# A change to a kernel

A Trainium2 kernel in raw Bass. Each change is traced through the code before it is run; then its result is given, and at the end why.

## The inputs

From the reference program:

~~~python
kernel_name = 'mk_flamingo_gated_d2_seqx_r4_b09ec0'
~~~

The reference program's inputs, by name, type and shape:

~~~text
x: float32 [32, 256, 256]
ctx_1024: float32 [32, 120, 256]
mask_BxS2_bf1: bool [32, 120]
g_xattn: float32 [2]
g_ffn: float32 [2]
L0_xattn_g_x: float32 [256]
L0_xattn_b_x: float32 [256]
L0_xattn_g_l: float32 [256]
L0_xattn_b_l: float32 [256]
L0_xattn_w_q: float32 [256, 512]
L0_xattn_w_kv: float32 [256, 1024]
L0_xattn_w_out: float32 [512, 256]
L0_xattn_g_o: float32 [256]
L0_xattn_b_o: float32 [256]
L0_ffn_Wr: float32 [256, 8]
L0_ffn_br: float32 [8]
L0_ffn_W1: float32 [8, 256, 1024]
L0_ffn_b1: float32 [8, 1024]
L0_ffn_W2: float32 [8, 1024, 256]
L0_ffn_b2: float32 [8, 256]
L1_xattn_Wq: float32 [256, 256]
L1_xattn_bq: float32 [256]
L1_xattn_Wk: float32 [256, 256]
L1_xattn_bk: float32 [256]
L1_xattn_Wv: float32 [256, 256]
L1_xattn_bv: float32 [256]
L1_xattn_Wo: float32 [256, 256]
L1_xattn_bo: float32 [256]
L1_ffn_Wr: float32 [256, 8]
L1_ffn_router_bias: float32 [8]
L1_ffn_Wg: float32 [4, 256, 128]
L1_ffn_Wu: float32 [4, 256, 128]
L1_ffn_Wd: float32 [4, 128, 256]
L1_ffn_conv_w: float32 [4, 1, 256]
L1_ffn_conv_b: float32 [256]
~~~

## The kernel

This version passes the check below. Parts that the changes do not touch are left out, as marked.

~~~python
from contextlib import ExitStack
import numpy as np
import concourse.bass as bass
from concourse import mybir
F32 = mybir.dt.float32
F32R = mybir.dt.float32r
BF16 = mybir.dt.bfloat16
U8 = mybir.dt.uint8
U16 = mybir.dt.uint16
U32 = mybir.dt.uint32
ALU = mybir.AluOpType
ACT = mybir.ActivationFunctionType
# ... lines 13 to 38 left out
def batches(eng, step, tail=1):
# ... lines 40 to 62 left out
def attend(nc, t, keep):
    ctx = ExitStack()
    with ctx:
# ... lines 66 to 122 left out
        rs1 = sb("a_rs1", [P, QT])
        stats2 = sb("a_stats2", [P, QT, 6])
        mv2 = sb("a_mv2", [P, QT, 2])
        var2 = sb("a_var2", [P, QT])
        nm2 = sb("a_nm2", [P, QT])
        rs2 = sb("a_rs2", [P, QT])
        sh2 = sb("a_sh2", [P, QT])
        x2h = sb("a_x2h", [P, 2, QT, D])
        rT = sb("a_rT", [P, KD, S])
        lg = sb("a_lg", [P, QT, E0])
        lmax = sb("a_lmax", [P, QT])
        le = sb("a_le", [P, QT, E0])
        lsum = sb("a_lsum", [P, QT])
        pr = sb("a_pr", [P, QT, E0])
        top = sb("a_top", [P, QT, E0])
        topi = sb("a_topi", [P, QT, E0], U32)
        topf = sb("a_topf", [P, QT, 2])
        oh = sb("a_oh", [P, QT, 2, E0])
        ohs = sb("a_ohs", [P, QT, E0], BF16)
        at_e = sb("a_at_e", [P, QT, 2, E0])
        pos = sb("a_pos", [P, QT, 2])
        at_b = sb("a_at_b", [P, QT, 2, E0])
        base = sb("a_base", [P, QT, 2])
        kept = sb("a_kept", [P, QT, 2])
        slot = sb("a_slot", [P, QT, 2])
        slot_s = sb("a_slot_s", [P, QT, 2])
        wsel = sb("a_wsel", [P, QT, 2])
        sidx = sb("a_sidx", [P, 2, QT * 2], U32)
        score = [pb(f"a_score{i}", [P, 512]) for i in range(3)]
        turned = pb("a_turned", [P, 2, 512])
        work = [pb(f"a_work{i}", [P, 512]) for i in range(2)]
        values = pb("a_values", [P, 512])
        SCORE_AT = ((0, 1), (2, 0), (1, 2), (0, 1), (2, 0), (1, 2), (0, 1), (0, 2))
        LOGITS_U, COUNTS_U = 1, 4
        logit_at = score[SCORE_AT[LOGITS_U][0]][:, 3 * P:3 * P + QT * E0]
        count_at = score[SCORE_AT[COUNTS_U][0]][:, 3 * P:3 * P + QT * E0]
        w_in = [sem(f"a_w_in{i}") for i in range(3)]
        first_in, small_in = sem("a_first_in"), sem("a_small_in")
        w_high, w_low = sem("a_w_high"), sem("a_w_low")
        const_ok = sem("a_const_ok")
        const_g = sem("a_const_g")
        waited = sem("a_waited")
        gate_ok = sem("a_gate_ok")
        zero_ok = sem("a_zero_ok")
        zeroed = sem("a_zeroed")
        xn_in = [sem(f"a_xn_in{i}") for i in range(2)]
        cn_in = [sem(f"a_cn_in{i}") for i in range(2)]
        xr_in = [sem(f"a_xr_in{i}") for i in range(2)]
        stats_ok, mv_ok, var_ok, rs_ok, xh_ok = (sem("a_" + s) for s in
                                                 ("stats_ok", "mv_ok", "var_ok", "rs_ok", "xh_ok"))
        xT_ok, cT_ok, kvx_ok, kvc_ok = (sem("a_" + s) for s in ("xT_ok", "cT_ok", "kvx_ok", "kvc_ok"))
        kvin_high, kvin_low = sem("a_kvin_high"), sem("a_kvin_low")
        proj_ok, proj_high, proj_low = (sem("a_" + s) for s in ("proj_ok", "proj_high", "proj_low"))
        mrow_ok, score_a, score_b, nmax_ok = (sem("a_" + s) for s in ("mrow_ok", "score_a", "score_b", "nmax_ok"))
        exp_ok, rden_ok, norm_ok = (sem("a_" + s) for s in ("exp_ok", "rden_ok", "norm_ok"))
        turned_ok, prob_high, prob_low = (sem("a_" + s) for s in ("turned_ok", "prob_high", "prob_low"))
        ctxv_ok, att_high, att_low = (sem("a_" + s) for s in ("ctxv_ok", "att_high", "att_low"))
        out_ok, stats1_ok, mv1_ok, var1_ok, rs1_ok = (sem("a_" + s) for s in
                                                      ("out_ok", "stats1_ok", "mv1_ok", "var1_ok", "rs1_ok"))
        y1_ok, xb_ok, x1_ok = (sem("a_" + s) for s in ("y1_ok", "xb_ok", "x1_ok"))
        x1_out = [sem(f"a_x1_out{i}") for i in range(2)]
        stats2_ok, mv2_ok, var2_ok, rs2_ok, x2h_ok = (sem("a_" + s) for s in
                                                      ("stats2_ok", "mv2_ok", "var2_ok", "rs2_ok", "x2h_ok"))
        rT_ok, rT_out, logit_ok, count_ok = (sem("a_" + s) for s in ("rT_ok", "rT_out", "logit_ok", "count_ok"))
        soft, le_ok, route = (sem("a_" + s) for s in ("soft", "le_ok", "route"))
        sent = keep["sent"]
        N_SOFT = 14
# ... lines 190 to 196 stand in the diff
        def projection(p, u, plane):
            kind, i = UNITS[u]
            bank = work[BANK[u]]
            if kind == "q":
                return bank[:].rearrange("p (m s) -> p m s", m=2), qT[:, p, plane, 2 * i:2 * i + 2], DH ** -0.5
            if kind == "k":
                return bank[:, 0:NKV], kT[:, p, plane, i], 1.0
            rows = C if i == 2 else P
            return (bank[0:rows].rearrange("p (m v d) -> p m v d", m=KI, v=2),
                    vo[0:rows, p, plane, i, :, 0:3:2], 1.0)
        def turned_at(a):
            return turned[:, a, 0:3 * P].rearrange("p (j q) -> p j q", j=3)
        def prob_at(m, i, plane, a):
            return prob2[:, m % 2, plane, a, :, i * P:(i + 1) * P]
        def known(b, lo, hi):
            return not isinstance(b, int) or lo <= b < hi
        ctx.callback(zero_semaphores, nc, sems)
        block = ctx.enter_context(nc.Block())
        def all_steps(eng, step):
            step(0, 0)
            step(1, 1)
            with eng.Fori(1, B // 2 - 1) as pair:
                step(pair * 2, 0)
                step(pair * 2 + 1, 1)
            for b in range(B - 2, B + 2):
                step(b, b % 2)
        def flags(b):
            return known(b, 0, B), known(b, 0, B - 1), known(b, 0, B - 2), known(b, 1, B + 1), known(b, 2, B + 2)
        @block.sync
        def _(eng):
            def load(b, p):
                at_least(eng, xh_ok, 3 * (b - 1))
                eng.dma_start(xn[:, p], t["x"][bass.ds(b, 1)].rearrange("o (k p) d -> p (o k) d", p=P)) \
                    .then_inc(xn_in[p], 16)
                eng.dma_start(cn[0:C, p], t["ctx"][bass.ds(b, 1)].rearrange("o c d -> c (o d)")) \
                    .then_inc(cn_in[p], 16)
            load(0, 0)
            eng.dma_start(ident[:], t["ident"]).then_inc(first_in, 16)
            for i, name in enumerate(("g_l", "b_l", "g_x", "b_x")):
                eng.dma_start(aff[:, i], t[name]).then_inc(first_in, 16)
            eng.dma_start(stage_q, t["w_q"].rearrange("(k p) n -> p k n", p=P)).then_inc(w_in[0], 16)
            eng.dma_start(stage_kv[:], t["w_kv"].rearrange("(k p) n -> p k n", p=P)).then_inc(w_in[1], 16)
            load(1, 1)
            small = [(tri[:].bitcast(U16), t["tri"]),
                     (firstrow[:].bitcast(U16), t["firstrow"]), (iota_e[:], t["iota_e"]), (slot0[:], t["slot0"]),
                     (mask_u8[:], t["mask"].partition_broadcast(P)),
                     (go[:], t["g_o"].partition_broadcast(P)), (bo[:], t["b_o"].partition_broadcast(P)),
                     (br[:], t["br"].partition_broadcast(P)),
                     (gate[:, 0:2], t["g_xattn"].partition_broadcast(P)),
                     (gate[:, 2:4], t["g_ffn"].partition_broadcast(P)),
                     (wr[:], t["Wr0"].rearrange("(k p) n -> p k n", p=P))]
            assert len(small) == N_SMALL
            for dst, src in small:
                eng.dma_start(dst, src).then_inc(small_in, 16)
            eng.dma_start(stage_o, t["w_out"].rearrange("(k p) n -> p k n", p=P)).then_inc(w_in[2], 16)
            eng.wait_ge(w_low, 2)
            for n in range(KD):
                eng.dma_start(stage_kv[:, n], t["W1"][0, n * P:(n + 1) * P]).then_inc(keep["w1_loaded"], 16)
            eng.wait_ge(zero_ok, 1)
            rows = P * 10
            with eng.Fori(0, E0 * SLOTS // rows) as n:
                eng.dma_start(t["slots"][bass.ts(n, rows)].rearrange("(p r t) d -> p r (t d)", p=P, t=2),
                              zeros.unsqueeze(1).to_broadcast([P, 5, 2 * D])) \
                    .then_inc(zeroed, 16)
            def step(b, p):
                at_least(eng, x1_ok, QT * (b - 1))
# ... lines 263 to 272 left out
            batches(eng, step)
            store(B - 1, 1)
            for p in range(2):
                eng.wait_ge(x1_out[p], 16 * (B // 2))
        @block.gpsimd
        def _(eng):
            nc.gpsimd.memset(zeros, 0.0).then_inc(zero_ok, 1)
            nc.gpsimd.memset(minus_half[:], -0.5).then_inc(const_g, 1)
            nc.gpsimd.memset(var[:], 1.0).then_inc(const_g, 1)
            nc.gpsimd.memset(nm[:], 0.0).then_inc(const_g, 1)
            eng.wait_ge(const_g, 3)
            def rsqrt(b, mean_var, mean_var_ok, n, v, v_ok, r, r_ok, scales, minus_mean=None, shift=None):
                per = len(scales) * (1 if shift is None else 2)
                of_r = 1 if shift is None else 2
                eng.wait_ge(mean_var_ok, n * (b + 1))
                by_itself(eng, waited)
                for lo, hi, rows, mul, add in scales:
                    nc.gpsimd.tensor_scalar(v[0:rows, lo:hi], mean_var[0:rows, lo:hi, 1], mul, add,
                                            ALU.mult, ALU.add).then_inc(v_ok, 1)
                    if shift is not None:
                        nc.gpsimd.tensor_scalar(minus_mean[0:rows, lo:hi], mean_var[0:rows, lo:hi, 0], -1.0, 0.0,
                                                ALU.mult, ALU.add).then_inc(v_ok, 1)
                eng.wait_ge(v_ok, per * (b + 1))
                nc.gpsimd.tensor_tensor(r[:], v[:], minus_half[:, 0:v.shape[1]], ALU.pow).then_inc(r_ok, 1)
                if shift is not None:
                    eng.wait_ge(r_ok, of_r * b + 1)
                    nc.gpsimd.tensor_tensor(shift[:], minus_mean[:], r[:], ALU.mult).then_inc(r_ok, 1)
            def norm0(b):
                at_least(eng, xh_ok, 3 * b)
                rsqrt(b, mv, mv_ok, 3, var, var_ok, rs, rs_ok,
                      ((0, 2, P, 1.0 + EPS, EPS * EPS), (2, 3, C, 1.0, EPS)), nm, sh)
            def normalise(b, u):
                eng.wait_ge(rden_ok, NG * b + u + 1)
                nc.gpsimd.tensor_tensor(prob[:, u % 2], prob[:, u % 2],
                                        rden[:, u % 2].unsqueeze(2).to_broadcast([P, 2, NKV]), ALU.mult) \
                    .then_inc(norm_ok, 1)
            def residual(b, p):
                eng.wait_ge(xr_in[p], 16 * (b // 2 + 1))
                at_least(eng, x1_ok, QT * b)
                nc.gpsimd.tensor_tensor(xb[:], xr[:, p], bo[:].unsqueeze(1).to_broadcast([P, QT, D]),
                                        ALU.add).then_inc(xb_ok, 1)
            def norm1(b):
                at_least(eng, x1_ok, QT * b)
                rsqrt(b, mv1, mv1_ok, QT, var1, var1_ok, rs1, rs1_ok, ((0, QT, P, 1.0, EPS),))
            def norm2(b):
                at_least(eng, x2h_ok, QT * b)
                rsqrt(b, mv2, mv2_ok, QT, var2, var2_ok, rs2, rs2_ok, ((0, QT, P, 1.0, EPS),), nm2, sh2)
            def dispatch(b, p, n):
                if n == 0:
                    eng.wait_ge(route, N_ROUTE * (b + 1))
                    eng.wait_ge(x2h_ok, QT * (b + 1))
                    by_itself(eng, waited)
                nc.gpsimd.indirect_dma_start(
                    out=t["slots"], out_offset=bass.IndirectOffsetOnAxis(ap=sidx[:, p, n:n + 1], axis=0),
                    in_=x2h[:, p, n // 2], in_offset=None, bounds_check=E0 * SLOTS - 1,
                    oob_is_err=False).then_inc(sent[p], 16)
            norm0(0)
            norm0(1)
            eng.wait_ge(zeroed, 16 * (E0 * SLOTS // (P * 10)))
            eng.wait_ge(const_ok, N_CONST)
            def step(b, p):
                has_b, has_n, has_t, has_r, has_s = flags(b)
                n, q, r, s = b + 1, 1 - p, b - 1, b - 2
                for u in range(NG):
                    if u == 0 and has_r:
                        normalise(r, NG - 1)
                    if u > 0 and has_b:
# ... lines 340 to 350 stand in the diff
                    if u == 7 and has_s:
                        for k in (1, 2, 3):
                            dispatch(s, p, k)
            all_steps(eng, step)
            for p in range(2):
                eng.wait_ge(sent[p], 16 * 2 * QT * (B // 2))
        @block.scalar
        def _(eng):
            eng.wait_ge(w_in[0], 16)
            nc.scalar.activation(wq[:, 0], stage_q, ACT.Copy).then_inc(w_high, 1)
            eng.wait_ge(w_in[1], 16)
            nc.scalar.activation(wkv[:, 0], stage_kv[:], ACT.Copy).then_inc(w_high, 1)
            eng.wait_ge(first_in, 16 * N_FIRST)
            def standardise(b, p):
                eng.wait_ge(rs_ok, 2 * (b + 1))
                at_least(eng, xT_ok, b)
                at_least(eng, cT_ok, b)
                for k in range(QT):
                    nc.scalar.activation(xh[:, k], xn[:, p, k], ACT.Identity, scale=rs[:, k:k + 1],
                                         bias=sh[:, k:k + 1]).then_inc(xh_ok, 1)
                nc.scalar.activation(xh[0:C, 2], cn[0:C, p], ACT.Identity, scale=rs[0:C, 2:3],
                                     bias=sh[0:C, 2:3]).then_inc(xh_ok, 1)
            def affine_x(b):
                eng.wait_ge(xT_ok, b + 1)
                at_least(eng, kvin_low, 2 * b - 1)
                for k in range(KD):
                    nc.scalar.activation(kvin[:, k, C:NKV], work[0][:, k * S:(k + 1) * S], ACT.Identity,
                                         bias=aff[:, 1, k:k + 1], scale=aff[:, 0, k:k + 1]).then_inc(kvx_ok, 1)
            def affine_c(b):
                eng.wait_ge(cT_ok, b + 1)
                at_least(eng, kvin_low, 2 * b)
                for k in range(KD):
                    nc.scalar.activation(kvin[:, k, 0:C], values[:, k * C:(k + 1) * C], ACT.Identity,
                                         bias=aff[:, 3, k:k + 1], scale=aff[:, 2, k:k + 1]).then_inc(kvc_ok, 1)
            def kvin_higher(b, p, part):
                lo, hi, made = ((C, NKV, kvx_ok), (0, C, kvc_ok))[part]
                eng.wait_ge(made, KD * (b + 1))
                at_least(eng, proj_ok, NU * (b - 1))
                nc.scalar.activation(kvin2[:, p, 0, :, lo:hi], kvin[:, :, lo:hi], ACT.Copy).then_inc(kvin_high, 1)
            def high(b, p, u):
                eng.wait_ge(proj_ok, NU * b + u + 1)
                src, dst, scale = projection(p, u, 0)
                if u in (unit("k", 0), unit("q", 1)):
                    at_least(eng, score_a, NG * (b - 1))
                    at_least(eng, score_b, NG * (b - 1))
                if u == unit("v", 2):
                    at_least(eng, ctxv_ok, KI * (b - 1))
                nc.scalar.activation(dst, src, ACT.Copy, scale=scale).then_inc(proj_high, 1)
            def exps(b, u):
                at_least(eng, turned_ok, 2 * (NG * b + u - 1))
                for a in range(2):
                    eng.wait_ge(nmax_ok, 2 * (NG * b + u) + a + 1)
                    nc.scalar.activation(prob[:, u % 2, a], score[SCORE_AT[u][a]][:, 0:NKV], ACT.Exp,
                                         bias=nmax[:, u % 2, a:a + 1],
                                         accum_out=den[:, u % 2, a:a + 1]).then_inc(exp_ok, 1)
            def turned_high(b, u):
                m, i = u // 2, u % 2
                if i == 0:
                    at_least(eng, ctxv_ok, KI * b + m - 1)
                for a in range(2):
                    eng.wait_ge(turned_ok, 2 * (NG * b + u) + a + 1)
                    nc.scalar.activation(prob_at(m, i, 0, a), turned_at(a), ACT.Copy).then_inc(prob_high, 1)
            def att_higher(b, m):
                eng.wait_ge(ctxv_ok, KI * b + m + 1)
                at_least(eng, out_ok, b)
                nc.scalar.activation(att2[:, 0, m], values[:, 0:S], ACT.Copy).then_inc(att_high, 1)
            def x1_standardise(b, p):
# ... lines 418 to 448 left out
            def step(b, p):
                has_b, has_n, has_t, has_r, has_s = flags(b)
                n, q, r, s = b + 1, 1 - p, b - 1, b - 2
                for u in range(NG):
                    if u == 0 and has_b:
# ... lines 454 to 456 left out
                    if u == 1 and has_r:
                        att_higher(r, 2)
                    if u == 2 and has_n:
# ... lines 460 to 462 left out
                    if u == 3 and has_r:
                        att_higher(r, 3)
                    if u == 5 and has_b:
                        att_higher(b, 0)
                    if u == 6 and has_n:
                        high(n, q, unit("q", 1))
                    if u == 7 and has_t:
                        affine_x(b + 2)
                    if u == 7 and has_b:
                        att_higher(b, 1)
                    if u < 2:
                        if has_r:
                            turned_high(r, NG - 2 + u)
                    elif has_b:
                        turned_high(b, u - 2)
                    if u == 0 and has_b:
                        high(b, p, unit("v", 2))
                    if u == 1 and has_b:
                        high(b, p, unit("v", 0))
                    if u == 2 and has_b:
                        high(b, p, unit("v", 1))
                    if has_n and u in (4, 5, 6):
                        high(n, q, unit("k", u - 4))
                    if u == 7 and has_n:
                        high(n, q, unit("q", 0))
                    if has_b:
                        exps(b, u)
                    if u == 0 and has_n:
                        kvin_higher(n, q, 0)
                    if u == 2 and has_n:
                        kvin_higher(n, q, 1)
                    if u == 5 and has_t:
                        standardise(b + 2, p)
                    if u == 6 and has_r:
# ... lines 497 to 499 left out
        def _(eng):
# ... lines 501 to 516 left out
            def lower(b, p, u):
                eng.wait_ge(proj_high, NU * b + u + 1)
                src, dst, scale = projection(p, u, 1)
                high = projection(p, u, 0)[1].bitcast(F32)
                if scale == 1.0:
                    low = nc.vector.tensor_tensor(dst, src, high, ALU.subtract)
                else:
                    low = nc.vector.scalar_tensor_tensor(dst, src, scale, high, ALU.mult, ALU.subtract)
                low.then_inc(proj_low, 1)
# ... lines 526 to 530 left out
            def row_max(b, u):
                for a, done in ((0, score_a), (1, score_b)):
                    eng.wait_ge(done, NG * b + u + 1)
                    nc.vector.tensor_reduce(nmax[:, u % 2, a:a + 1], score[SCORE_AT[u][a]][:, 0:NKV], AX.X,
                                            ALU.max, negate=True).then_inc(nmax_ok, 1)
            def over_sum(b, u):
                eng.wait_ge(exp_ok, 2 * (NG * b + u + 1))
                nc.vector.reciprocal(rden[:, u % 2], den[:, u % 2]).then_inc(rden_ok, 1)
# ... lines 539 to 616 left out
                then(nc.vector.tensor_tensor(ohs[:], oh[:, :, 0], oh[:, :, 1], ALU.add))
                assert step == N_SOFT
            def counts_in(b):
                eng.wait_ge(soft, N_SOFT * (b + 1))
                eng.wait_ge(count_ok, b + 1)
                if known(b, 0, B - 2):
                    eng.wait_ge(score_a, NG * (b + 2) + COUNTS_U + 1)
                counts = count_at.rearrange("p (t e) -> p t e", t=QT)
                nc.vector.tensor_tensor(at_e[:], oh[:], counts.unsqueeze(2).to_broadcast([P, QT, 2, E0]),
                                        ALU.mult).then_inc(route, 1)
            def place(b, p):
                step = 1
                def then(*instructions):
                    nonlocal step
                    step += len(instructions)
                    for instruction in instructions:
                        instruction.then_inc(route, 1)
                    eng.wait_ge(route, N_ROUTE * b + step)
                at_least(eng, sent[p], 16 * 2 * QT * (b // 2))
                first_row = slot0[:, bass.ds(b, 1)].rearrange("p o e -> p (o e)")
                then(nc.vector.tensor_tensor(at_b[:].rearrange("p t k e -> p (t k) e"),
                                             oh[:].rearrange("p t k e -> p (t k) e"),
                                             first_row.unsqueeze(1).to_broadcast([P, QT * 2, E0]), ALU.mult))
                then(nc.vector.reduce_sum(pos[:], at_e[:], AX.X),
                     nc.vector.reduce_sum(base[:], at_b[:], AX.X))
                then(nc.vector.tensor_scalar(kept[:], pos[:], float(CAP), None, ALU.is_lt),
                     nc.vector.scalar_tensor_tensor(slot[:], pos[:], float(CAP - 1), base[:], ALU.min, ALU.add))
                then(nc.vector.tensor_scalar(slot_s[:], kept[:], -float(NOWHERE), float(NOWHERE), ALU.mult, ALU.add),
                     nc.vector.tensor_tensor(wsel[:], top[:, :, 0:2], kept[:], ALU.mult))
                then(nc.vector.tensor_tensor(sidx[:, p], slot[:].rearrange("p t k -> p (t k)"),
                                             slot_s[:].rearrange("p t k -> p (t k)"), ALU.add),
                     nc.vector.tensor_scalar(keep["weight"][:, bass.ds(b, 1)].rearrange("p o n -> p (o n)"),
                                             wsel[:].rearrange("p t k -> p (t k)"), tgate[:, 2:3], None, ALU.mult),
                     nc.vector.tensor_copy(keep["row"][:, bass.ds(b, 1)].rearrange("p o n -> p (o n)"),
                                           slot[:].rearrange("p t k -> p (t k)")))
                assert step == N_ROUTE
            stat(0, 0)
            nc.vector.memset(turned[:], 0.0).then_inc(const_ok, 1)
            nc.vector.memset(vo[:, :, :, :, :, 1].bitcast(F32), 0.0).then_inc(const_ok, 1)
            stat(1, 1)
            def weights_lower(n, both, whole):
                eng.wait_ge(w_high, n + 1)
                nc.vector.tensor_tensor(both[:, 1], whole, both[:, 0].bitcast(F32), ALU.subtract) \
                    .then_inc(w_low, 1)
            weights_lower(0, wq, stage_q)
            weights_lower(1, wkv, stage_kv[:])
            kvin_lower(0, 0, 0)
            kvin_lower(0, 0, 1)
            eng.wait_ge(small_in, 16 * N_SMALL)
            mask_line(0, 0)
            for u in range(unit("k", 3)):
                lower(0, 0, u)
            eng.wait_ge(gate_ok, 1)
            nc.vector.tensor_scalar(go[:], go[:], tgate[:, 0:1], None, ALU.mult).then_inc(const_ok, 1)
            nc.vector.tensor_scalar(bo[:], bo[:], tgate[:, 0:1], None, ALU.mult).then_inc(const_ok, 1)
            nc.vector.tensor_copy(keep["gate"][:], tgate[:]).then_inc(const_ok, 1)
            weights_lower(2, wo, stage_o)
            eng.wait_ge(const_ok, N_CONST)
            def step(b, p):
                has_b, has_n, has_t, has_r, has_s = flags(b)
                n, q, r, s = b + 1, 1 - p, b - 1, b - 2
                for u in range(NG):
                    if u == 0 and has_b:
                        lower(b, p, unit("k", 3))
                    if u == 1 and has_r:
                        att_lower(r, 2)
                    if u == 3 and has_r:
# ... lines 684 to 696 stand in the diff
                            turned_low(r, NG - 2 + u)
                    elif has_b:
                        turned_low(b, u - 2)
                    if u == LOGITS_U and has_s:
                        logits_in(s)
                    if u == COUNTS_U and has_s:
# ... lines 703 to 721 stand in the diff
                        kvin_lower(n, q, 0)
                    if u == 2 and has_s:
                        choose(s)
                    if u == 3 and has_n:
                        kvin_lower(n, q, 1)
                    if u == 3 and has_t:
                        stat(b + 2, p)
                    if u == 5 and has_r:
                        out_norm(r, q)
                        x1_stat(r, q)
                    if u == 6 and has_s:
                        place(s, p)
                    if u == 6 and has_n:
                        mask_line(n, q)
            all_steps(eng, step)
        @block.tensor
        def _(eng):
            def turn_x(b):
                eng.wait_ge(xh_ok, 3 * (b + 1))
                at_least(eng, proj_low, NU * (b - 1) + unit("k", 2) + 1)
                for k in range(KD):
                    for i in range(QT):
                        last = nc.tensor.transpose(work[0][:, k * S + i * P:k * S + (i + 1) * P],
                                                   xh[:, i, k * P:(k + 1) * P], ident[:])
                last.then_inc(xT_ok, 1)
            def turn_c(b):
                eng.wait_ge(xh_ok, 3 * (b + 1))
                at_least(eng, kvc_ok, KD * b)
                at_least(eng, att_low, KI * (b - 2) + 3)
                for k in range(KD):
                    last = nc.tensor.transpose(values[:, k * C:(k + 1) * C],
                                               xh[0:C, 2, k * P:(k + 1) * P], ident[0:C, 0:C])
                last.then_inc(cT_ok, 1)
            def project(b, p, u):
                kind, i = UNITS[u]
                if u == unit("k", 0):
                    eng.wait_ge(kvin_low, 2 * (b + 1))
                    at_least(eng, proj_low, NU * b)
# ... lines 760 to 766 stand in the diff
                    eng.wait_ge(proj_low, NU * b + unit("q", 1) + 1)
                elif u == unit("k", 3):
                    eng.wait_ge(proj_low, NU * b + unit("k", 2) + 1)
                    if not (isinstance(b, int) and b >= B - 1):
                        eng.wait_ge(kvx_ok, KD * (b + 2))
                elif u == unit("v", 2):
                    eng.wait_ge(proj_low, NU * b + unit("q", 0) + 1)
# ... lines 774 to 780 stand in the diff
                        cols = slice((2 * i + m) * P, (2 * i + m + 1) * P)
                        last = split_product(nc, out[:, m * S:(m + 1) * S], lambda a, k: wq[:, a, k, cols],
                                             lambda a, k: kvin2[:, p, a, k, C:NKV], KD)
                elif kind == "k":
                    cols = slice(i * P, (i + 1) * P)
                    last = split_product(nc, out[:, 0:NKV], lambda a, k: wkv[:, a, k, cols],
                                         lambda a, k: kvin2[:, p, a, k, :], KD)
                else:
                    lo, hi = ((C, C + P), (C + P, NKV), (0, C))[i]
                    last = split_product(nc, out[0:hi - lo, :], lambda a, k: kvin2[:, p, a, k, lo:hi],
                                         lambda a, k: wkv[:, a, k, INNER:], KD)
                last.then_inc(proj_ok, 1)
            def scores(b, p, u):
                m, i = u // 2, u % 2
                at_least(eng, exp_ok, 2 * (NG * b + u - 1) + 1)
                if u == 0:
                    eng.wait_ge(mrow_ok, b + 1)
                if i == 0:
                    eng.wait_ge(proj_low, NU * b + (unit("q", 0) if m < 2 else unit("k", m)) + 1)
                for w, (plane_q, plane_k) in enumerate(PASSES):
                    for a in range(2):
                        rows = slice(64 * a, 64 * a + 64)
                        nc.tensor.matmul(score[SCORE_AT[u][a]][:, 0:NKV], qT[rows, p, plane_q, m, i * P:(i + 1) * P],
                                         kT[rows, p, plane_k, m], start=w == 0, stop=False)
                for a, done in ((0, score_a), (1, score_b)):
                    rows = slice(64 * a, 64 * a + 64)
                    nc.tensor.matmul(score[SCORE_AT[u][a]][:, 0:C], firstrow[rows], mask_row[rows, p],
                                     start=False, stop=True).then_inc(done, 1)
            def turn_prob(b, u):
                eng.wait_ge(norm_ok, NG * b + u + 1)
                for a in range(2):
                    at_least(eng, prob_low, 2 * (NG * b + u - 1) + a + 1)
                    for j, lo, hi in ((0, C, C + P), (1, C + P, NKV), (2, 0, C)):
                        last = nc.tensor.transpose(turned[0:hi - lo, a, j * P:(j + 1) * P],
                                                   prob[:, u % 2, a, lo:hi], ident[:])
                    last.then_inc(turned_ok, 1)
            def times_v(b, p, m):
                eng.wait_ge(prob_low, 2 * (NG * b + 2 * m + 2))
                if m == 0:
                    eng.wait_ge(proj_low, NU * (b + 1))
                    at_least(eng, att_low, KI * b)
                    if not (isinstance(b, int) and b >= B - 1):
                        eng.wait_ge(kvc_ok, KD * (b + 2))
                elif m == 1:
                    eng.wait_ge(att_low, KI * b + 1)
                elif m == 2:
                    at_least(eng, rT_out, b)
                    eng.wait_ge(att_low, KI * b + 2)
                else:
                    eng.wait_ge(att_low, KI * b + 3)
                    if not (isinstance(b, int) and b >= B - 2):
                        eng.wait_ge(kvc_ok, KD * (b + 3))
                out = values[:, 0:S]
                todo = [(a, v, w, j) for a in range(2) for j in range(3) for v, w in PASSES]
                for n, (a, v, w, j) in enumerate(todo):
                    rows = P if j < 2 else C
                    last = nc.tensor.matmul(
                        out, vo[0:rows, p, v, j, m].rearrange("p c d -> p (c d)")[:, a * DH:a * DH + P],
                        prob2[0:rows, m % 2, w, a, j], start=n == 0, stop=n == len(todo) - 1)
                last.then_inc(ctxv_ok, 1)
            def output(b):
# ... lines 842 to 848 stand in the diff
                            eng.wait_ge(att_low, KI * b + k + 1)
                        last = split_product(nc, work[1][:, i * D:(i + 1) * D],
                                             lambda a, _: att2[:, a, k, i * P:(i + 1) * P],
                                             lambda a, _: wo[:, a, k], 1, start=k == 0, stop=k == KI - 1)
                last.then_inc(out_ok, 1)
            def router_turn(b, p, bank_free):
                eng.wait_ge(x2h_ok, QT * (b + 1))
                eng.wait_ge(att_low, KI * (b + 1) + (2 if bank_free else 0))
                for k in range(KD):
                    for i in range(QT):
                        last = nc.tensor.transpose(values[:, k * S + i * P:k * S + (i + 1) * P],
                                                   x2h[:, p, i, k * P:(k + 1) * P], ident[:])
                last.then_inc(rT_ok, 1)
            def router_logits(b):
                eng.wait_ge(rT_out, b + 1)
                eng.wait_ge(exp_ok, 2 * (NG * (b + 2) + LOGITS_U) - 1 if known(b, 0, B - 2) else 2 * NG * B)
                for i in range(QT):
                    for k in range(KD):
                        last = nc.tensor.matmul(logit_at[:, i * E0:(i + 1) * E0], rT[:, k, i * P:(i + 1) * P],
                                                wr[:, k], start=k == 0, stop=k == KD - 1)
                last.then_inc(logit_ok, 1)
            def router_count(b):
                eng.wait_ge(soft, N_SOFT * (b + 1))
                eng.wait_ge(exp_ok, 2 * (NG * (b + 2) + COUNTS_U) - 1 if known(b, 0, B - 2) else 2 * NG * B)
                for i in range(QT):
                    for k in range(i + 1):
                        last = nc.tensor.matmul(count_at[:, i * E0:(i + 1) * E0], tri[:, 0 if k == i else 1],
                                                ohs[:, k], start=k == 0, stop=k == i)
                last.then_inc(count_ok, 1)
            eng.wait_ge(first_in, 16 * N_FIRST)
            turn_x(0)
            turn_c(0)
            eng.wait_ge(w_low, 2)
            for kind, i in (("k", 0), ("k", 1), ("q", 1), ("k", 2)):
                project(0, 0, unit(kind, i))
            turn_x(1)
            project(0, 0, unit("q", 0))
            project(0, 0, unit("k", 3))
            eng.wait_ge(small_in, 16 * N_SMALL)
            eng.wait_ge(const_ok, N_CONST)
            def step(b, p):
                has_b, has_n, has_t, has_r, has_s = flags(b)
                n, q, r, s = b + 1, 1 - p, b - 1, b - 2
                for u in range(NG):
                    if u < 2:
                        if has_r:
                            turn_prob(r, NG - 2 + u)
                    elif has_b:
                        turn_prob(b, u - 2)
                    if u == 0 and has_b:
                        project(b, p, unit("v", 2))
                    if u == 1 and has_b:
                        project(b, p, unit("v", 0))
                    if u == 2 and has_b:
# ... lines 903 to 908 stand in the diff
                        router_logits(s)
                    if u == COUNTS_U and has_s:
                        router_count(s)
                    if has_b:
                        scores(b, p, u)
                    if u == 0 and has_r:
                        times_v(r, q, 2)
                    if u == 1 and has_n:
                        turn_c(n)
                    if u == 2 and has_r:
                        times_v(r, q, 3)
                    if u == 3 and has_r:
                        output(r)
                    if u == 4 and has_b:
                        times_v(b, p, 0)
                    if u == 5 and has_n:
# ... lines 925 to 932 stand in the diff
                        router_turn(r, q, has_b)
            all_steps(eng, step)
N_FIRST = 5
N_SMALL = 11
N_CONST = 5
CH = 2 * P
NC = SLOTS // CH
PIECES = 4
LATE = (("WqT", KD * D), ("WkT", KD * D), ("WvT", KD * D), ("WoT", KD * D),
        ("Wg", EM * KD * P), ("Wu", EM * KD * P), ("Wd", EM * D), ("Wr1", KD * E1))
LATE_AT = {name: sum(size for _, size in LATE[:n]) for n, (name, _) in enumerate(LATE)}
LATE_SIZE = sum(size for _, size in LATE)
def experts(nc, t, keep):
    ctx = ExitStack()
    with ctx:
        def sb(name, shape, dt=F32):
            return ctx.enter_context(nc.sbuf_tensor(name, shape, dt))
        def pb(name, shape):
            return ctx.enter_context(nc.psum_tensor(name, shape, F32))
        sems = []
        def sem(name):
            sems.append(ctx.enter_context(nc.semaphore(name)))
            return sems[-1]
        w1_in = keep["w1_in"]
        w2_in = sb("e_w2_in", [P, KH, D])
        w1 = sb("e_w1", [P, 2, 2, KD, HID], F32R)
        w2 = sb("e_w2", [P, 2, 2, KH, D], F32R)
        b1 = sb("e_b1", [P, KH, E0])
        b2 = sb("e_b2", [P, E0, D])
        ident = sb("e_ident", [P, P])
        rows = sb("e_rows", [P, 2, 2, D])
        rowsT = sb("e_rowsT", [P, 2, 2, KD, CH], F32R)
        hidden = sb("e_hidden", [P, KH, CH])
        hidden2 = sb("e_hidden2", [P, 2, 2, KH, CH], F32R)
        y = sb("e_y", [P, 2, 2, D])
        turned = pb("e_turned", [P, KD * CH])
        first = pb("e_first", [P, 4, 512])
        second = [pb(f"e_second{i}", [P, 2, D]) for i in range(2)]
        ident_in, small_in = sem("e_ident_in"), sem("e_small_in")
        w_in = [sem(f"e_w_in{i}") for i in range(PIECES)]
        waited = sem("e_waited")
        w_high, w_low = sem("e_w_high"), sem("e_w_low")
        rows_in = [sem(f"e_rows_in{i}") for i in range(2)]
        turned_ok, rows_high, rows_low = sem("e_turned_ok"), sem("e_rows_high"), sem("e_rows_low")
        first_ok, relu_ok, hid_high, hid_low = (sem("e_" + s) for s in
                                                ("first_ok", "relu_ok", "hid_high", "hid_low"))
        second_ok, y_ok = sem("e_second_ok"), sem("e_y_ok")
        y_out = [sem(f"e_y_out{i}") for i in range(2)]
        late_w = sb("e_late_w", [P, LATE_SIZE])
        late = keep["late"]
        late_in, late_high, late_low = keep["late_in"], keep["late_high"], keep["late_low"]
        def late_piece(n):
            cols = slice(n * LATE_SIZE // PIECES, (n + 1) * LATE_SIZE // PIECES)
            return late_w[:, cols], late[:, 0, cols], late[:, 1, cols]
        def piece(p, n, plane):
            if n < 2:
                return w1_in[:, n], w1[:, p, plane, n]
            half = slice((n - 2) * KH // 2, (n - 1) * KH // 2)
            return w2_in[:, half], w2[:, p, plane, half]
        def rounds(eng, step):
            def pair(e0, last):
                for p in range(2):
                    for c in range(NC):
                        step((e0 + p) * NC + c, e0 + p, p, c, (p * NC + c) % 2,
                             NC * (1 - p) + NC - 1 - c if last else NC)
            pair(0, False)
            with eng.Fori(1, E0 // 2 - 1) as n:
# ... lines 1000 to 1004 left out
        def _(eng):
# ... lines 1006 to 1027 left out
            for name, size in LATE:
# ... lines 1029 to 1032 left out
                elif name == "Wd":
# ... lines 1034 to 1050 left out
        def _(eng):
# ... lines 1052 to 1080 left out
            def step(g, e, p, c, q, left):
# ... lines 1082 to 1088 left out
                elif c < PIECES:
# ... lines 1090 to 1093 left out
        def _(eng):
# ... lines 1095 to 1124 left out
            def step(g, e, p, c, q, left):
# ... lines 1126 to 1132 left out
                elif c < PIECES:
# ... lines 1134 to 1182 left out
def finish(nc, t, keep):
    ctx = ExitStack()
    with ctx:
# ... lines 1186 to 1346 left out
        def _(eng):
# ... lines 1348 to 1379 left out
            def lower(b, high_ok, done, dst, src, high, low_ok, count=1):
                eng.wait_ge(high_ok, count)
                if done is not None:
                    at_least(eng, *done)
                nc.gpsimd.tensor_tensor(dst, src, high.bitcast(F32), ALU.subtract).then_inc(low_ok, 1)
            def cx_lower(b):
                lower(b, cx_high, (a_ok, b), cx[:, 1], cf[:], cx[:, 0], cx_low, b + 1)
            def hid_lower(b, j):
                es = slice(2 * j, 2 * j + 2)
                lower(b, hid_high, (down_ok, 2 * b), hid2[:, 1, es], hid[:, es], hid2[:, 0, es], hid_low,
# ... lines 1390 to 2052 left out
~~~

## The check

Each version is built for the chip and then run in the instruction-level simulator with its race detector on. The run must end, and the outputs must be finite and agree with the reference within bounds. A version can fail by a data race, a semaphore race, a deadlock, NaN or inf, wrong values, a read of memory that it has not written, or a refusal by the build. The simulator fills memory that was never written with NaN and refuses most reads of bytes that still belong to an earlier tile. The race detector takes semaphore waits and drains, with what follows from them, as order. Queue order serves between TensorE's matmuls and transposes, except in the row-tile case below; on another engine it does not order a compute instruction's write after an earlier compute instruction's read, whatever the distance. It also counts as data races, when nothing orders them, two engines on one PSUM bank and 32-partition quadrant, reads included; two matmuls from different row tiles of one tiling mode into one bank and quadrant; and two Pool instructions in which different Q7 cores both read or both write the same 16 partitions, the cores being counted from each operand's start partition. A wait on an engine's compute instruction covers its earlier compute instructions. Most reads of SBUF or PSUM bytes last written under another tensor's name are refused, padding included.

## Change 1, to the kernel above

~~~diff
--- before.py
+++ after.py
@@ -190,7 +190,7 @@
         N_ROUTE = 11
         NG = 2 * KI
         UNITS = (("k", 0), ("k", 1), ("q", 1), ("k", 2), ("q", 0), ("k", 3), ("v", 2), ("v", 0), ("v", 1))
-        BANK = (0, 0, 1, 0, 1, 0, 1, 0, 0)
+        BANK = (0, 0, 1, 0, 1, 0, 1, 0, 1)
         NU = len(UNITS)
         def unit(kind, i):
             return UNITS.index((kind, i))
@@ -340,11 +340,11 @@
                         normalise(b, u - 1)
                     if u == 3 and has_r:
                         residual(r, q)
-                    if u == 3 and has_t:
+                    if u == 4 and has_t:
                         norm0(b + 2)
                     if u == 4 and has_r:
                         norm1(r)
-                    if u == 5 and has_r:
+                    if u == 6 and has_r:
                         norm2(r)
                     if u == 6 and has_s:
                         dispatch(s, p, 0)
@@ -684,13 +684,15 @@
                         att_lower(r, 3)
                     if u == 5 and has_b:
                         att_lower(b, 0)
+                    if u == 6 and has_b:
+                        over_sum(b, u - 1)
                     if u == 6 and has_n:
                         lower(n, q, unit("q", 1))
                     if u == 7 and has_b:
                         att_lower(b, 1)
                     if u == 0 and has_r:
                         over_sum(r, NG - 1)
-                    if u > 0 and has_b:
+                    if u > 0 and u != 6 and has_b:
                         over_sum(b, u - 1)
                     if u < 2:
                         if has_r:
@@ -703,19 +705,19 @@
                         counts_in(s)
                     if u == 7 and has_n:
                         lower(n, q, unit("q", 0))
+                    if has_b:
+                        row_max(b, u)
                     if u == 0 and has_b:
                         lower(b, p, unit("v", 2))
                     if u == 1 and has_b:
                         lower(b, p, unit("v", 0))
                     if u == 2 and has_b:
                         lower(b, p, unit("v", 1))
-                    if has_n and u in (4, 5, 6):
-                        lower(n, q, unit("k", u - 4))
-                    if has_b:
-                        row_max(b, u)
                     if u == 4 and has_r:
                         out_stat(r)
                         out_centre(r)
+                    if has_n and u in (4, 5, 6):
+                        lower(n, q, unit("k", u - 4))
                     if u == 1 and has_s:
                         logits_shift(s)
                     if u == 1 and has_n:
@@ -760,7 +762,7 @@
                 elif u == unit("q", 1):
                     at_least(eng, y1_ok, QT * (b - 1))
                     if isinstance(b, int) and b == 1:
-                        eng.wait_ge(proj_low, unit("v", 2) + 1)
+                        eng.wait_ge(proj_low, NU)
                 elif u == unit("k", 2):
                     eng.wait_ge(proj_low, NU * b + unit("k", 1) + 1)
                 elif u == unit("q", 0):
@@ -774,7 +776,7 @@
                 elif u == unit("v", 0):
                     eng.wait_ge(proj_low, NU * b + unit("k", 3) + 1)
                 else:
-                    eng.wait_ge(proj_low, NU * b + u)
+                    eng.wait_ge(proj_low, NU * b + unit("v", 2) + 1)
                 out = work[BANK[u]]
                 if kind == "q":
                     for m in range(2):
@@ -842,7 +844,7 @@
                 if isinstance(b, int) and b == 0:
                     eng.wait_ge(w_low, 3)
                 if not (isinstance(b, int) and b >= B - 1):
-                    eng.wait_ge(proj_low, NU * (b + 1) + unit("v", 2) + 1)
+                    eng.wait_ge(proj_low, NU * (b + 2))
                 for i in range(QT):
                     for k in range(KI):
                         if i == 0:
@@ -903,6 +905,8 @@
                         project(b, p, unit("v", 1))
                     if has_n and u in (4, 5, 6):
                         project(n, q, unit("k", u - 4))
+                    if u == 7 and has_t:
+                        turn_x(b + 2)
                     if u == 7 and has_n:
                         project(n, q, unit("q", 0))
                     if u == LOGITS_U and has_s:
@@ -925,8 +929,6 @@
                         project(n, q, unit("q", 1))
                     if u == 6 and has_b:
                         times_v(b, p, 1)
-                    if u == 6 and has_t:
-                        turn_x(b + 2)
                     if u == 7 and has_n:
                         project(n, q, unit("k", 3))
                     if u == 7 and has_r:
~~~

### Trace

1. The diff, hunk by hunk.
 - `BANK`: unit 8 (`("v", 1)`) moves from `work[0]` to `work[1]`.
 - GpSimd step: `norm0(b + 2)` moves from u 3 to 4, `norm2(r)` from u 5 to 6. Semaphores `rs_ok`, `rs2_ok`.
 - Vector step: `over_sum(b, 5)` moves to before `lower(n, q, unit("q", 1))` at u 6.
 - Vector step: `row_max` goes before the v lowerings. The k lowerings go after `out_stat`/`out_centre`.
 - `project`, q1 branch, batch 1: wait on `proj_low` rises from `unit("v", 2) + 1` = 7 to `NU` = 9.
 - `project`, `else` branch: wait on `proj_low` changes from `NU * b + u` to `NU * b + unit("v", 2) + 1`.
 - `output`: wait changes from `NU * (b + 1) + 7` to `NU * (b + 2)`.
 - Tensor step: `turn_x(b + 2)` moves from late u 6 to u 7, before q0. Bank `work[0]`.

2. Numbering. `UNITS` gives k0=0, k1=1, q1=2, k2=3, q0=4, k3=5, v2=6, v0=7, v1=8, and `NU` = 9. After the change `work[0]` carries k0, k1, k2, k3, v0 and the turned x. `work[1]` carries q1, q0, v2, v1 and the output product.

3. Does v1 overwrite v2 in `work[1]` too early? v1 of batch b waits for `proj_low` 9b+7, which is the lowering of v2. `lower` itself first waits on `proj_high`, so the ScalarE copy has also read the bank. The write of v1 is ordered by this wait.

4. Does `output(r)` overwrite v1(b), with b = r+1? The new wait is 9(r+2) = 9(b+1), the count after v1(b) is lowered. For r = B-2 it is 9B, which batch B-1 reaches. For r = B-1 the wait is skipped, and by then `output(B-2)` has already waited for 9B. It closes on `eng.wait_ge(proj_low, NU * (b + 2))`.

5. Does q1(n) overwrite v1(b) or the output? For n ≥ 2, `at_least(eng, y1_ok, QT * (b - 1))` covers the output of r, and step 4's wait lies before that output. For n = 1 there is no output yet, and the new count 9 covers v1(0). Ordered.

6. Which units take the `else` branch? The chain in `project` reads: `if u == unit("k", 0)`, `elif u == unit("q", 1)`, `elif u == unit("k", 2)`, then `elif` for q0, k3, v2, v0, then `else`. The named units are 0, 2, 3, 4, 5, 6, 7. The remaining units are 8 (v1) and also 1 (k1). There is no left-out marker inside the chain, and neither of the two diff hunks in it adds a branch for k1.

7. What did the old `else` give k1? `NU * b + u` with u = 1 is 9b+1: k0 lowered, which is exactly the count needed to reuse `work[0]`. For v1 it was 9b+8: v0 lowered. The one expression served both units. The new expression is 9b+7 for both.

8. First trip on the tensor queue. The prologue runs `for kind, i in (("k", 0), ("k", 1), ("q", 1), ("k", 2)): project(0, 0, unit(kind, i))`. `project(0, 0, 0)` waits for `kvin_low` 2, writes `work[0]` and brings `proj_ok` to 1. `project(0, 0, 1)` then executes `eng.wait_ge(proj_low, 0 + 6 + 1)`, that is 7.

9. Can `proj_low` reach 7 by some other path? The only increment printed is in `lower`, one per unit. The Vector prologue runs `for u in range(unit("k", 3)): lower(0, 0, u)`, five units, 0 to 4. `lower(0, 0, 0)` waits for `proj_high` 1, which `high` supplies after `proj_ok` 1. `proj_low` becomes 1.
   `lower(0, 0, 1)` waits for `proj_high` 2. ScalarE's `high` for k1 waits for `proj_ok` ≥ 0 + 1 + 1 = 2. `proj_ok` 2 comes from `last.then_inc(proj_ok, 1)` at the end of `project(0, 0, 1)`, the call that is waiting.
   The ScalarE prologue is left out, but any order of its calls meets the same condition inside `high`.

10. Closing the ring: TensorE waits for `proj_low` 7, VectorE holds it at 1 waiting for `proj_high` 2, and ScalarE cannot pass `proj_ok` 2. Even without the blocked `lower`, the seventh increment belongs to v2(0), which TensorE issues only in `step(0, 0)`, after the prologue. No other engine can release it. The wait is a plain `wait_ge`, not `at_least`, so no branch on a small b drops it.

11. Could an earlier fault appear before this point? Before k1 the tensor queue has run only the `first_in` wait, `turn_x(0)`, `turn_c(0)`, the `w_low` wait and k0, none of which the diff alters. The k0 write follows `kvin_low` 2, whose inputs come from the affine copies of the turned x and c. The moved GpSimd, Vector and tensor lines all sit inside `step`, which the tensor engine never enters. No new race precedes the hang.

12. The remaining places, briefly. `turn_x(b + 2)` at u 7 waits for `NU * (b + 1) + unit("k", 2) + 1`, so k2(n) has left `work[0]`. k3(n) then waits for `kvx_ok` at KD(b+3), after `affine_x(b + 2)` has read the turn. That order holds.
    `norm0(b + 2)` at u 4 still precedes ScalarE's `standardise(b + 2, p)` at u 5. `norm2(r)` at u 6 follows `x1_stat(r, q)` at Vector u 5.
    `over_sum(b, 5)` needs `exps(b, 5)`, issued in ScalarE's u 5; the `u != 6` guard keeps it to a single call.
    `row_max` before the v lowerings needs `scores(b, u)`, which TensorE issues after v2, v0 or v1. Those wait only on lowerings from earlier slots: 9b+5, 9b+6 and 9b+7. None closes a cycle.

13. Weighing. The bank move and its three companion waits are consistent for v1, the output and q1. The `else` line also governs k1, and its fixed count makes k1 of batch 0 wait for the lowering of v2, a unit issued five projections later on the same queue. This happens on every schedule, in the prologue, before any other altered line can matter. The forecast is a deadlock with TensorE stopped at `project(0, 0, unit("k", 1))` and `proj_low` at 1 of 7.

Verdict before the run: it deadlocks (chance of passing: 2 in 100).

### Result

The version deadlocked.

~~~text
DeadlockException: Deadlock detected!
simulate(): machine quiescent with 49 timeline(s) still parked — deadlock:
  core 0 I-1796: parked on SemWait { wait: SyncWait { sync_type: semaphore, id: 139, ant_name: Some("a_proj_high"), wait_mode: sem_ge_imm, wait_value: Some(2), wait_reg: None }, receive_overhead_ns: 7 }
  core 0 I-214: parked on SemWait { wait: SyncWait { sync_type: semaphore, id: 115, ant_name: Some("a_const_ok"), wait_mode: sem_ge_imm, wait_value: Some(5), wait_reg: None }, receive_overhead_ns: 8 }
  core 0 I-3373: parked on SemWait { wait: SyncWait { sync_type: semaphore, id: 140, ant_name: Some("a_proj_low"), wait_mode: sem_ge_imm, wait_value: Some(7), wait_reg: None }, receive_overhead_ns: 29 }
[cut]
~~~

## Trying a fix

Steps 6 to 10 found this fault: I-3373 on `a_proj_low` 7 is the k1 projection of batch 0, and I-1796 on `a_proj_high` 2 is its lowering. The `else` needs a separate count for each of its two units. The message is cut.

~~~diff
--- before.py
+++ after.py
@@ -777,5 +777,5 @@
                     eng.wait_ge(proj_low, NU * b + unit("k", 3) + 1)
                 else:
-                    eng.wait_ge(proj_low, NU * b + unit("v", 2) + 1)
+                    eng.wait_ge(proj_low, NU * b + (unit("v", 2) + 1 if kind == "v" else u))
                 out = work[BANK[u]]
                 if kind == "q":
~~~

For k1 the wait is again 9b+1, the lowering of k0, which is complete without k1. For v1 it stays 9b+7, the last user of `work[1]`. The output and q1 waits at 9(b+2) and 9 cover v1 as before. The risk is a second fault in the moved step lines that the prologue hang hid; their printed waits show no cycle, though some ScalarE and VectorE bodies are left out. Chance of passing: 88 in 100.

The patched version passed the check.

The run confirms that the conditional count ends the hang and that no second fault lay behind it in the simulator; the patched version was not run on a chip. It is a cure: each of the two units waits for the lowering of the unit before it in its own bank. It adds no further order and gives up no part of the change. The moved step lines passed together, so no run proves any one hunk alone.

## Why change 1 failed

The rule comes from the code: a wait must not count an increment that depends on work queued behind it on the same engine. Before the change `NU * b + u` kept this for both units, because it counts only the lowerings of units projected before unit u. It was also enough for the bank, since each of the two reused the bank of the unit just before it. The Trainium skill's page on debugging hangs names unsatisfiable semaphore waits as a cause of hangs, so a chip would hang too (not run).

The trace in hindsight. Steps 6 to 10 decided the case, and they hold. Step 9 dealt with the left-out ScalarE prologue through the printed wait inside `high`.

In step 12, the claim that `norm2(r)` follows `x1_stat(r, q)` rests on a helper whose body is left out.

The patched version keeps the bank move and the other moves, so its pass bears out the orderings of steps 3 to 5 and 12 taken together, for the simulator only.

To carry over. When a bank reassignment replaces a formula in a shared `else` by one unit's fixed count, list every unit that reaches that branch, and evaluate the new wait for each on the first batch against the increments that can arrive without the work queued behind it.
